# A change to a kernel

A Trainium2 kernel in raw Bass. Each change is traced through the code before it is run; then its result is given, and at the end why.

## The inputs

From the reference program:

~~~python
kernel_name = 'mk_adj_preln_d2_adj_r2_4b70e5'
_drawn_inputs = setup_inputs
def setup_inputs(seed: int=0):
    np.random.seed(seed)
    _w = jnp.asarray
    def _rec_inputs():
        import jax
        import jax.numpy as jnp
        _gk = jax.random.key(seed)
        x = -0.0002928 + 1 * jax.random.normal(jax.random.fold_in(_gk, 1), (4096, 256), jnp.float32)
        _a = jax.random.bernoulli(jax.random.fold_in(_gk, 2), 0.00390625, (4096, 4096))
        _a = jnp.logical_or(_a, jnp.swapaxes(_a, -1, -2))
        _a = jnp.logical_or(_a, jnp.eye(4096, dtype=bool))
        adj = _a
        return (x, adj)
    x, adj = _rec_inputs()
    def _L0_gnn_setup():
        import jax, jax.numpy as jnp
        import numpy as np
        N = 4096
        D_IN = 256
        D_HID = 512
        D_OUT = 256
        N_NEIGHS = 16
        key = jax.random.key(seed)
        k1, k2, k3 = jax.random.split(key, 3)
        x = jax.random.normal(k1, (N, D_IN), dtype=jnp.float32)
        rows = jnp.arange(N)[:, None]
        cols = (rows + 1 + jnp.arange(N_NEIGHS)[None, :]) % N
        fake_edge_mask = jnp.zeros((N, N), dtype=jnp.bool_).at[rows, cols].set(True)
        real_edge_mask = jnp.zeros((N, N), dtype=jnp.bool_)
        W1 = jax.random.normal(k2, (D_IN, D_HID), dtype=jnp.float32) * (1.0 / np.sqrt(D_IN))
        b1 = jnp.zeros((D_HID,), dtype=jnp.float32)
        W2 = jax.random.normal(k3, (D_HID, D_OUT), dtype=jnp.float32) * (1.0 / np.sqrt(D_HID))
        b2 = jnp.zeros((D_OUT,), dtype=jnp.float32)
        return {'x': x, 'real_edge_mask': real_edge_mask, 'fake_edge_mask': fake_edge_mask, 'W1': W1, 'b1': b1, 'W2': W2, 'b2': b2}
    _L0_gnn_all = _L0_gnn_setup()
    _L0_gnn_in = {k: v for k, v in _L0_gnn_all.items() if k in ('W1', 'b1', 'W2', 'b2')}
    del _L0_gnn_all
    def _L1_gnn_setup():
        import jax, jax.numpy as jnp
        import numpy as np
        N = 4096
        D = 256
        NEG = -1e+30
        key = jax.random.key(seed)
        ks = jax.random.split(key, 5)
        neuron_states = jax.random.normal(ks[0], (N, D), dtype=jnp.float32)
        adjacency = jax.random.bernoulli(ks[1], 0.05, (N, N))
        Wq = jax.random.normal(ks[2], (D, D), dtype=jnp.float32) / np.sqrt(D)
        Wk = jax.random.normal(ks[3], (D, D), dtype=jnp.float32) / np.sqrt(D)
        Wv = jax.random.normal(ks[4], (D, D), dtype=jnp.float32) / np.sqrt(D)
        return {'neuron_states': neuron_states, 'adjacency': adjacency, 'Wq': Wq, 'Wk': Wk, 'Wv': Wv}
    _L1_gnn_all = _L1_gnn_setup()
    _L1_gnn_in = {k: v for k, v in _L1_gnn_all.items() if k in ('Wq', 'Wk', 'Wv')}
    del _L1_gnn_all
    return {'x': x, 'adj': adj, 'L0_gnn_W1': _L0_gnn_in['W1'], 'L0_gnn_b1': _L0_gnn_in['b1'], 'L0_gnn_W2': _L0_gnn_in['W2'], 'L0_gnn_b2': _L0_gnn_in['b2'], 'L1_gnn_Wq': _L1_gnn_in['Wq'], 'L1_gnn_Wk': _L1_gnn_in['Wk'], 'L1_gnn_Wv': _L1_gnn_in['Wv']}
def setup_inputs(seed=0):
    import zlib
    import numpy as np
    out = dict(_drawn_inputs(seed))
    spreads = {'L0_gnn_b1': (0.0, 0.1), 'L0_gnn_b2': (0.0, 0.1)}
    factors = {}
    for name, (base, spread) in spreads.items():
        noise = np.random.default_rng([zlib.crc32(name.encode()), seed]).standard_normal(out[name].shape)
        drawn = base * np.exp(spread * noise) if base else spread * noise
        out[name] = jnp.asarray(drawn.astype(out[name].dtype))
    for name, factor in factors.items():
        out[name] = (out[name] * factor).astype(out[name].dtype)
    return out
~~~

## The kernel

This version passes the check below. Parts that the changes do not touch are left out, as marked.

~~~python
import math
from contextlib import ExitStack
import concourse.bass as bass
from concourse import mybir
F32, F16, U8 = mybir.dt.float32, mybir.dt.float16, mybir.dt.uint8
I32, U32 = mybir.dt.int32, mybir.dt.uint32
ALU, ACT, AX = mybir.AluOpType, mybir.ActivationFunctionType, mybir.AxisListType
P = 128
N, D, HID = 4096, 256, 512
CH = 512
NC = N // CH
KT = N // P
TC = CH // P
DH = D // P
HB = HID // P
GR = 4
GW = N // GR
NW = GW // 128
NEIGH = 16
PAIRS = N // 2
EPS = 1e-5
SCAN_AT = [2, 5, 7, 16]
TR_H2_AT = [20, 23]
EARLY = 2
FIRST_SCAN_AT = [12, 16, 22, 28]
H_SCALE = 2048.0
P_SCALE = 16384.0
NEG = -1.0e30
NEG_FLOOR = -5.0e29
TINY = 1e-30
ST_RING, X_RING, QK_RING = 8, 8, 2
AHEAD = 2
LAG = 5
V_W = D + 2
class Chain:
    def __init__(self, engine, sem, per):
        self.engine, self.sem, self.per = engine, sem, per
    def begin(self, chunk):
        self.chunk, self.n = chunk, 0
    def then(self, instruction):
        instruction.then_inc(self.sem, 1)
        self.n += 1
        self.engine.wait_ge(self.sem, self.chunk * self.per + self.n)
    def end(self):
        assert self.n == self.per, (self.n, self.per)
def build(nc, x, adj, w1, b1, w2, b2, wq, wk, wv, out):
    x2_dram = nc.dram_tensor("x2_scratch", (N, D), F32, kind="Internal").ap()
    h_dram = nc.dram_tensor("h_scratch", (N, 2 * D), F16, kind="Internal").ap()
    with ExitStack() as ctx:
        mem = Memory(nc, ctx)
        sync0, pool0, vector0, scalar0, tensor0 = layer0(nc, mem, x, adj, w1, b1, w2, b2, wq, wk, wv, h_dram, x2_dram)
        sync1, pool1, vector1, scalar1, tensor1 = layer1(nc, mem, adj, x2_dram, out)
        block = ctx.enter_context(nc.Block())
        @block.sync
        def _(sp):
            sync1(sp, sync0(sp))
        @block.gpsimd
        def _(pool):
            pool0(pool)
            pool1(pool)
        @block.vector
        def _(dve):
            vector1(dve, vector0(dve))
        @block.scalar
        def _(act):
            scalar1(act, scalar0(act))
        @block.tensor
        def _(pe):
            tensor1(pe, tensor0(pe))
class Memory:
    BIG, SMALL = 64 * 1024, 52 * 1024
    def __init__(self, nc, ctx):
        self.nc, self.ctx = nc, ctx
        self.h2t = self.sb("h2t", [P, DH, 2, N], F16)
        self.v_hi = self.sb("v_hi", [P, KT, V_W], F16)
        self.v_lo = self.sb("v_lo", [P, KT, D], F16)
        self.ident = self.sb("ident", [P, P], F32)
        self.ones = self.sb("ones", [P, P], F32)
        self.ident16 = self.sb("ident16", [P, P], F16)
        self.a_sp = self.sb("a_sp", [P, DH, 2, D], F16)
        self.exp_scale = self.sb("exp_scale", [P, 1], F32)
        self.wvt = self.sb("wvt", [P, DH, D], F32)
        self.big = self.sb("big", [P, self.BIG], U8)
        self.small = self.sb("small", [P, self.SMALL], U8)
        self.adj_pair = self.sb("adj_pair", [P, 2, N], U8)
        self.rows_a = self.sb("rows_a", [P, TC, D], F32)
        self.rows_b = self.sb("rows_b", [P, TC, D], F32)
        self.rows_c = self.sb("rows_c", [P, TC, D], F32)
        self.banks = ctx.enter_context(nc.psum_tensor("banks", [P, 8, CH], F32))
    def sb(self, name, shape, dt):
        return self.ctx.enter_context(self.nc.sbuf_tensor(name, shape, dt))
    def sem(self, name):
        return self.ctx.enter_context(self.nc.semaphore(name))
class Cut:
    def __init__(self, place):
        self.place, self.at = place, 0
    def __call__(self, shape, dt):
        size = {F32: 4, F16: 2, U8: 1, mybir.dt.int8: 1}[dt] * math.prod(shape)
        part = self.place[:, self.at:self.at + size].bitcast(dt)
        self.at += size
        names = "abcd"[:len(shape)]
        return part.rearrange(f"p ({' '.join(names)}) -> p {' '.join(names)}",
                              **dict(zip(names[1:], shape[1:]))) if len(shape) > 1 else part
def layer0(nc, mem, x, adj, w1, b1, w2, b2, wq, wk, wv, h_dram, x2_dram):
    sb, sem = mem.sb, mem.sem
    ident, ones, ident16 = mem.ident, mem.ones, mem.ident16
    h2t, v_hi, v_lo = mem.h2t, mem.v_hi, mem.v_lo
    a_sp, exp_scale, wvt = mem.a_sp, mem.exp_scale, mem.wvt
    cut = Cut(mem.big)
    h_j = cut([KT, 2, D], F16)
    adj_t = cut([NW, CH, 4], U8)
    adj_blk = cut([CH // 32, GW], U8)
    assert cut.at == mem.BIG
    cut = Cut(mem.small)
    st = cut([ST_RING, CH], F16)
    act_t = cut([HB, CH], F32)
    w1_sb = cut([DH, HID], F32)
    w2_sb = cut([HB, D], F32)
    cum = cut([2, PAIRS], F16)
    hid_t = cut([DH, CH], F32)
    h_nat = cut([TC, 2, D], F16)
    sign_out = cut([PAIRS], mybir.dt.int8)
    thr_diag = cut([TC, P], F32)
    thr_b = cut([CH], F32)
    h_16 = cut([2, D], F16)[0:NEIGH, :, :]
    fill_t = cut([CH], F16)[0:NEIGH, :]
    h2_st = cut([2, TC, D], F16)
    assert cut.at <= mem.SMALL
    adj_nat = mem.adj_pair
    x_in, x2_sb, h32 = mem.rows_a, mem.rows_b, mem.rows_c
    b1_sb = sb("b1_sb", [P, HB], F32)
    b2_b = sb("b2_b", [P, D], F32)
    sixteen_i = sb("sixteen_i", [P, P], F16)
    j_col = sb("j_col", [P, KT], F32)
    half_col = sb("half_col", [P, 2], F32)
    acc = sb("acc", [P, TC, 2], F32)
    thr = sb("thr", [P, 3, TC], F32)
    fill_na = sb("fill_na", [P, TC, NEIGH], F16)
    fill_run = sb("fill_run", [P, TC, NEIGH], F16)
    fill_need = sb("fill_need", [P, TC], F32)
    sixteen = sb("sixteen", [P, 1], F32)
    pool_pad = sb("pool_pad", [P, 1], F32)
    fill = sb("fill", [P, TC, NEIGH], F16)
    stats = sb("stats", [P, TC, 6], F32)
    mv = sb("mv", [P, TC, 2], F32)
    rs = sb("rs", [P, TC, 2], F32)
    var = sb("var", [P, TC], F32)
    wait_pad = sb("wait_pad", [P, 1], F32)
    std = sb("std", [P, TC], F32)
    inv = sb("inv", [P, TC, 2], F32)
    x_all = h2t[:, :, :, :].rearrange("p h s n -> p (h s n)").bitcast(F32).rearrange("p (k m) -> p k m", k=KT)
    scratch = v_lo[:, :, :].rearrange("p k m -> p (k m)").bitcast(F32)
    def part(at, width):
        return scratch[:, at * KT:(at + width) * KT].rearrange("p (t n) -> p t n", n=width)
    ln1_set = (part(0, 6), part(6, 2), part(8, 1)[:, :, 0], part(9, 1)[:, :, 0], part(10, 2), part(12, 2))
    ln2_set = (stats, mv, var[:, :], std[:, :], inv, rs)
    wq_sb, wk_sb, wv_sb, a_f = (act_t[:, i, :].rearrange("p (h d) -> p h d", h=DH) for i in range(4))
    b2_sb = hid_t[0:1, 0, 0:D]
    j_int = hid_t[:, 1, 0:KT].bitcast(I32)
    a_abs = sb("a_abs", [P, 4], F32)
    sc = sb("sc", [1, 4], F32)
    res_ps = mem.banks[:, 0:2, :]
    hid_ps = mem.banks[:, 2:4, :]
    mlp_ps = mem.banks[:, 4:6, :].rearrange("p b (t d) -> p (b t) d", d=D)
    thr_ps = mem.banks[:, 6, :]
    tr_ps = mem.banks[:, 7, :].bitcast(F16).rearrange("p (s n) -> p s n", s=2)
    a_ps = mem.banks[:, 2, :].rearrange("p (h d) -> p h d", h=DH)
    wvt_ps = mem.banks[:, 3, :].rearrange("p (h d) -> p h d", h=DH)
    m_ps = mem.banks[:, 4, 0:P + 1]
    b2_ps = mem.banks[:, 5, 0:D]
    w_loaded = sem("mlp_weights_loaded")
    x_loaded = [sem(f"x_loaded{i}") for i in range(2)]
    qkv_loaded, shared_consts, zeroed = sem("qkv_loaded"), sem("shared_consts"), sem("zeroed")
    a_copied = sem("a_copied")
    a_done, wvt_done, b2_done, row_done, bc_done = sem("a_done"), sem("wvt_done"), sem("b2_done"), sem("row_done"), sem("bc_done")
    max_ready, scale_ready, setup_chain, setup_done, b2_ready = sem("a_max_ready"), sem("scale_ready"), sem("setup_chain"), sem("setup_done"), sem("b2_ready")
    xin_biased = sem("xin_biased")
    consts = sem("l0_consts")
    pool_chain = sem("l0_pool_chain")
    h_scaled, h_hi_done, h_lo_done, h_stored = sem("h_scaled"), sem("h_hi_done"), sem("h_lo_done"), sem("h_stored")
    h_relu, h16_loaded, ln_ready = sem("h_relu"), sem("h16_loaded"), sem("ln_ready")
    ln1_chain, prep_chain, ln2_chain = sem("ln1_chain"), sem("prep_chain"), sem("ln2_chain")
    nat_loaded = [sem(f"nat_loaded{i}") for i in range(2)]
    blk_loaded, scanned, transposed, counted = sem("blk_loaded"), sem("scanned"), sem("transposed"), sem("counted")
    tile_read, diag_ready, need_ready = sem("tile_read"), sem("diag_ready"), sem("need_ready")
    thr_done, fill_tr_done, thr_copied, fill_copied = sem("thr_done"), sem("fill_tr_done"), sem("thr_copied"), sem("fill_copied")
    st_ready, st_used, hnat_loaded, res_done = sem("st_ready"), sem("st_used"), sem("hnat_loaded"), sem("res_done")
    hid_in_ready, hid_done, act_ready, mlp_done = sem("hid_in_ready"), sem("hid_done"), sem("act_ready"), sem("mlp_done")
    xin_loaded, x2_added, x2_stored = sem("xin_loaded"), sem("x2_added"), sem("x2_stored")
    std1_done, std2_done, var2_ready = sem("std1_done"), sem("std2_done"), sem("var2_ready")
    ln2_ready, h2_relu, h2_hi, h2_lo = sem("ln2_ready"), sem("h2_relu"), sem("h2_hi"), sem("h2_lo")
    h2_tr, h2_copied, v_stored = sem("h2_tr"), sem("h2_copied"), sem("v_stored")
    def rows(t, c):
        return t[bass.ds(c * CH, CH), :].rearrange("(t p) m -> p t m", p=P)
    def sync(sp):
        def load_nat(c, t):
            n = c * TC + t
            if not (isinstance(c, int) and n < 2):
                sp.wait_ge(scanned, n - 1)
                sp.wait_ge(tile_read, n - 1)
            sp.dma_start(adj_nat[:, t % 2, :], adj[bass.ds(c * CH + t * P, P), :]).then_inc(nat_loaded[t % 2], 16)
        def load_blk(c):
            if not (isinstance(c, int) and c == 0):
                sp.wait_ge(transposed, c)
            for g in range(GR):
                src = adj[bass.ds(c * CH, CH), g * GW:(g + 1) * GW].rearrange("(i c) m -> c i m", c=32)
                sp.dma_start(adj_blk[32 * g:32 * (g + 1), :, :], src).then_inc(blk_loaded, 16)
        load_nat(0, 0)
        load_nat(0, 1)
        HW = NW // 2
        def in_k_order(t, half, g, m):
            return t[g * GW + half * HW * P:g * GW + (half + 1) * HW * P, :]\
                .rearrange("(w r b) m -> r w (b m)", r=32, b=4)
        for half in range(2):
            for g in range(GR):
                sp.dma_start(x_all[32 * g:32 * (g + 1), 16 * half:16 * (half + 1), :]
                             .rearrange("p (w b) m -> p w (b m)", b=4), in_k_order(x, half, g, D))\
                    .then_inc(x_loaded[half], 16)
            if half == 0:
                load_nat(0, 2)
                load_nat(0, 3)
        load_blk(0)
        for dst, src in ((wq_sb, wq), (wk_sb, wk), (wv_sb, wv)):
            sp.dma_start(dst, src.rearrange("(o p) d -> p o d", p=P)).then_inc(qkv_loaded, 16)
        sp.dma_start(b1_sb[:, :], b1.rearrange("(o p) -> p o", p=P), allow_slow_non_contiguous=True).then_inc(w_loaded, 16)
        sp.dma_start(b2_sb, b2.rearrange("(a n) -> a n", a=1)).then_inc(w_loaded, 16)
        sp.dma_start(w1_sb, w1.rearrange("(o p) n -> p o n", p=P)).then_inc(w_loaded, 16)
        sp.dma_start(w2_sb, w2.rearrange("(o p) n -> p o n", p=P)).then_inc(w_loaded, 16)
        load_nat(1, 0)
        load_nat(1, 1)
        load_blk(1)
        def store_h(half):
            sp.wait_ge(h_hi_done, HW * (half + 1))
            sp.wait_ge(h_lo_done, HW * (half + 1))
            for g in range(GR):
                sp.dma_start(in_k_order(h_dram, half, g, 2 * D), h_j[32 * g:32 * (g + 1), 16 * half:16 * (half + 1), :, :]
                             .rearrange("p (w b) s m -> p w (b s m)", b=4)).then_inc(h_stored, 16)
# ... lines 238 to 262 left out
        def finish_rows(c):
            sp.wait_ge(x2_added, c + 1)
            sp.dma_start(rows(x2_dram, c), x2_sb[:, :, :]).then_inc(x2_stored, 16)
        def store_values(c):
            sp.wait_ge(h2_hi, c + 1)
            sp.wait_ge(h2_lo, c + 1)
            sp.dma_start(v_hi[:, bass.ds(c * TC, TC), 0:D], h2_st[:, 0, :, :]).then_inc(v_stored, 16)
            sp.dma_start(v_lo[:, bass.ds(c * TC, TC), :], h2_st[:, 1, :, :]).then_inc(v_stored, 16)
# ... lines 271 to 276 left out
        def adjacency_read():
            sp.wait_ge(scanned, TC * NC)
            sp.wait_ge(tile_read, TC * NC)
        def values_stored():
            store_values(NC - 1)
            sp.wait_ge(x2_stored, 16 * NC)
            sp.wait_ge(v_stored, 32 * NC)
# ... lines 284 to 305 left out
        def falses(c, t):
            pool.wait_ge(nat_loaded[t % 2], 16 * (c * 2 + t // 2 + 1))
            if t == 0 and not (isinstance(c, int) and c == 0):
                pool.wait_ge(diag_ready, c)
            if not (isinstance(c, int) and c == 0 and t == 0):
                pool.wait_ge(tile_read, TC * c + t)
            nc.gpsimd.tensor_tensor(pool_pad[:, :], sixteen[:, :], sixteen[:, :], ALU.subtract)
            nc.gpsimd.tensor_copy(fill_na[:, t, :], adj_nat[:, t % 2, 0:NEIGH]).then_inc(tile_read, 1)
        def need(c, t):
            pool.wait_ge(scanned, TC * c + t + 1)
            nc.gpsimd.tensor_tensor(fill_need[:, t:t + 1], sixteen[:, :], cum[:, t % 2, PAIRS - 1:PAIRS],
                                    ALU.subtract).then_inc(need_ready, 1)
        def ln2_low(c):
            pool.wait_ge(h2_hi, c + 1)
            if not (isinstance(c, int) and c == 0):
                pool.wait_ge(v_stored, 32 * c)
                pool.wait_ge(h2_tr, 2 * c)
            nc.gpsimd.tensor_tensor(h2_st[:, 1, :, :], h32[:, :, :], h2_st[:, 0, :, :], ALU.subtract)\
                .then_inc(h2_lo, 1)
        def bias_rows(c):
            pool.wait_ge(xin_loaded, 16 * (c + 1))
            for t in range(TC):
                nc.gpsimd.tensor_tensor(x_in[:, t, :], x_in[:, t, :], b2_b[:, :], ALU.add).then_inc(xin_biased, 1)
        def h_low(w):
            k = slice(4 * w, 4 * (w + 1))
            pool.wait_ge(h_hi_done, w + 1)
            nc.gpsimd.tensor_tensor(h_j[:, k, 1, :], x_all[:, k, :], h_j[:, k, 0, :], ALU.subtract)\
                .then_inc(h_lo_done, 1)
        def chunk(c, more=True):
            if more:
                for t in range(TC - 1):
                    falses(c + 1, t)
                    need(c + 1, t)
            bias_rows(c)
            if more:
                falses(c + 1, TC - 1)
            ln2_low(c - 1)
            if more:
                need(c + 1, TC - 1)
# ... lines 345 to 371 left out
        def row_stats(src, stats, tiles):
            for t in tiles:
                last = nc.vector.bn_stats(stats[:, t, :], src[:, t, :])
            return last
        def row_var(last, chain, ready, at, tiles):
            stats, mv, var = at[0:3]
            chain.then(last)
            nc.vector.memset(wait_pad[:, :], 0.0)
            for t in range(tiles):
                last = nc.vector.bn_aggr(mv[:, t, :], stats[:, t, :])
            chain.then(last)
            nc.vector.tensor_single_scalar(var, mv[:, :, 1], EPS, ALU.add).then_inc(ready, 1)
        def row_scale(chain, done, before, at):
            mv, var, std, inv, rs = at[1:]
            dve.wait_ge(done, before)
            chain.then(nc.vector.reciprocal(inv[:, :, 0], std))
            chain.then(nc.vector.tensor_tensor(inv[:, :, 1], inv[:, :, 0], inv[:, :, 0], ALU.mult))
            chain.then(nc.vector.scalar_tensor_tensor(inv[:, :, 1], inv[:, :, 1], -0.5 * H_SCALE, var,
                                                      ALU.mult, ALU.mult))
            chain.then(nc.vector.scalar_tensor_tensor(rs[:, :, 0], inv[:, :, 1], 1.5 * H_SCALE, inv[:, :, 0],
                                                      ALU.add, ALU.mult))
            return nc.vector.scalar_tensor_tensor(rs[:, :, 1], mv[:, :, 0], -1.0, rs[:, :, 0],
                                                  ALU.mult, ALU.mult)
        def scan_tile(c, t):
            n = c * TC + t
            dve.wait_ge(nat_loaded[t % 2], 16 * (c * 2 + t // 2 + 1))
            if not (isinstance(c, int) and n < 2):
                dve.wait_ge(counted, 2 * (n - 1))
                dve.wait_ge(need_ready, n - 1)
            pairs = adj_nat[:, t % 2, :].rearrange("p (n b) -> p n b", b=2)
            nc.vector.tensor_tensor_scan(cum[:, t % 2, :], pairs[:, :, 0], pairs[:, :, 1], 0.0,
                                         ALU.add, ALU.add).then_inc(scanned, 1)
        def transpose_chunk(c):
            dve.wait_ge(blk_loaded, 16 * GR * (c + 1))
            if not (isinstance(c, int) and c == 0):
                dve.wait_ge(st_ready, KT * c)
            src = adj_blk[:, :, :].bitcast(U32)
            dst = adj_t[:, :, :, :].rearrange("p w i b -> p (w i b)").bitcast(U32)\
                .rearrange("p (w i) -> p w i", w=NW)
            for i in range(CH // 32):
                last = nc.vector.transpose(dst[:, :, 32 * i:32 * (i + 1)],
                                           src[:, i, :].rearrange("p (w r) -> p w r", w=NW))
            last.then_inc(transposed, 1)
            dve.wait_ge(transposed, c + 1)
# ... lines 416 to 438 left out
        def select_tile(c, k):
            if not (isinstance(c, int) and c == 0 and k < ST_RING):
                dve.wait_ge(st_used, c * KT + k - ST_RING + 1)
            nc.vector.scalar_tensor_tensor(st[:, k % ST_RING, :], thr_b[:, :], j_col[:, k:k + 1],
                                           adj_t[:, k // 4, :, k % 4], ALU.is_ge, ALU.mult)\
                .then_inc(st_ready, 1)
        def ln2_stats(c):
            ln2.begin(c)
            dve.wait_ge(mlp_done, c + 1)
            dve.wait_ge(xin_biased, TC * (c + 1))
            if not (isinstance(c, int) and c == 0):
                dve.wait_ge(x2_stored, 16 * c)
            nc.vector.tensor_tensor(x2_sb[:, :, :], mlp_ps[:, :, :], x_in[:, :, :], ALU.add).then_inc(x2_added, 1)
            dve.wait_ge(x2_added, c + 1)
            if not (isinstance(c, int) and c == 0):
                dve.wait_ge(h2_relu, TC * c)
            row_var(row_stats(x2_sb, stats, range(TC)), ln2, var2_ready, ln2_set, TC)
        def ln2_scale(c):
            row_scale(ln2, std2_done, c + 1, ln2_set).then_inc(ln2_ready, 1)
            ln2.end()
# ... lines 459 to 485 left out
        def setup_max():
            dve.wait_ge(a_copied, 1)
            nc.vector.tensor_reduce(out=a_abs[:, 0:1], in_=a_f, axis=AX.XY, op=ALU.max,
                                    apply_absolute_value=True).then_inc(max_ready, 1)
        def setup_scale():
            dve.wait_ge(row_done, 1)
            setup.then(nc.vector.tensor_reduce(out=sc[0:1, 0:1], in_=m_ps[0:1, 0:P], axis=AX.X, op=ALU.max))
            setup.then(nc.vector.tensor_scalar(sc[0:1, 0:1], sc[0:1, 0:1], 2.0 ** -40, 1.0 / 128, ALU.max, ALU.mult))
            setup.then(nc.vector.reciprocal(sc[0:1, 1:2], sc[0:1, 0:1]))
            nc.vector.tensor_single_scalar(sc[0:1, 2:3].bitcast(U32), sc[0:1, 1:2].bitcast(U32), 0x7F800000,
                                           ALU.bitwise_and).then_inc(scale_ready, 1)
        def setup_split():
            dve.wait_ge(bc_done, 1)
            setup.then(nc.vector.tensor_copy(a_abs[:, 2:3], m_ps[:, P:P + 1]))
            setup.then(nc.vector.tensor_single_scalar(a_abs[:, 3:4], a_abs[:, 2:3], H_SCALE, ALU.mult))
            setup.then(nc.vector.reciprocal(exp_scale[:, :], a_abs[:, 3:4]))
            setup.then(nc.vector.tensor_scalar(a_sp[:, :, 0, :], a_f, a_abs[:, 2:3], None, ALU.mult))
            nc.vector.scalar_tensor_tensor(a_sp[:, :, 1, :], a_f, a_abs[:, 2:3], a_sp[:, :, 0, :],
                                           ALU.mult, ALU.subtract).then_inc(setup_done, 1)
            setup.end()
# ... lines 506 to 526 left out
        def relu_rows(src, done):
            for t in range(TC):
                nc.scalar.activation(h32[:, t, :], src[:, t, :], ACT.Relu, bias=rs[:, t, 1:2],
                                     scale=rs[:, t, 0:1]).then_inc(done, 1)
        def count_tile(c, t):
            act.wait_ge(scanned, c * TC + t + 1)
            if t == 0 and not (isinstance(c, int) and c == 0):
                act.wait_ge(diag_ready, c)
            for s in range(2):
                n = 2 * (c * TC + t) + s
                if not (isinstance(c, int) and n == 0):
                    act.wait_ge(counted, n)
                nc.scalar.activation(sign_out[:, :], cum[:, t % 2, :], ACT.Sign, bias=half_col[:, s:s + 1],
                                     scale=-1.0, accum_out=acc[:, t, s:s + 1]).then_inc(counted, 1)
        def copy_prep(c):
            act.wait_ge(thr_done, c + 1)
            nc.scalar.activation(thr_b[:, :], thr_ps[:, :], ACT.Copy).then_inc(thr_copied, 1)
            act.wait_ge(fill_tr_done, c + 1)
            nc.scalar.activation(fill_t[:, :], tr_ps[0:NEIGH, 0, :], ACT.Copy).then_inc(fill_copied, 1)
        def ln2_std(c):
            act.wait_ge(var2_ready, c + 1)
            nc.scalar.activation(std[:, :], var[:, :], ACT.Sqrt).then_inc(std2_done, 1)
        def ln2_rows(c):
            act.wait_ge(ln2_ready, c + 1)
            if not (isinstance(c, int) and c == 0):
                act.wait_ge(h2_lo, c)
            relu_rows(x2_sb, h2_relu)
            act.wait_ge(h2_relu, TC * (c + 1))
            if not (isinstance(c, int) and c == 0):
                act.wait_ge(v_stored, 32 * c)
                act.wait_ge(h2_tr, 2 * c)
            nc.scalar.activation(h2_st[:, 0, :, :], h32[:, :, :], ACT.Copy).then_inc(h2_hi, 1)
        def copy_h2t(c):
            for h in range(DH):
                act.wait_ge(h2_tr, DH * c + h + 1)
                nc.scalar.activation(h2t[:, h, :, bass.ds(c * CH, CH)], tr_ps[:, :, :], ACT.Copy)\
                    .then_inc(h2_copied, 1)
        def mlp_in(c):
            act.wait_ge(res_done, c + 1)
            if not (isinstance(c, int) and c == 0):
                act.wait_ge(hid_done, HB * c)
            nc.scalar.activation(hid_t[:, :, :], res_ps[:, :, :], ACT.Copy, scale=1.0 / (NEIGH * H_SCALE))\
                .then_inc(hid_in_ready, 1)
        def mlp_relu(c):
            for b in range(HB):
                act.wait_ge(hid_done, HB * c + b + 1)
                if b == 0 and not (isinstance(c, int) and c == 0):
                    act.wait_ge(mlp_done, c)
                nc.scalar.activation(act_t[:, b, :], hid_ps[:, b % 2, :], ACT.Relu, bias=b1_sb[:, b:b + 1])\
                    .then_inc(act_ready, 1)
# ... lines 577 to 638 left out
        def gather_tile(c, k):
            if isinstance(c, int) and c == 0 and k % 4 == 0:
                pe.wait_ge(h_lo_done, k // 4 + 1)
            pe.wait_ge(st_ready, c * KT + k + 1)
            for h in range(DH):
                for s in range(2):
                    last = nc.tensor.matmul(res_ps[:, h, :], h_j[:, k, s, h * P:(h + 1) * P],
                                            st[:, k % ST_RING, :], start=(k == 0 and s == 0), stop=False)
            last.then_inc(st_used, 1)
# ... lines 648 to 663 left out
        def mlp_up(c):
            if isinstance(c, int) and c == 0:
                pe.wait_ge(setup_done, 2)
            pe.wait_ge(hid_in_ready, c + 1)
            for b in range(HB):
                if not (isinstance(c, int) and c == 0 and b < 2):
                    pe.wait_ge(act_ready, HB * c + b - 1)
                for h in range(DH):
                    last = nc.tensor.matmul(hid_ps[:, b % 2, :], w1_sb[:, h, b * P:(b + 1) * P], hid_t[:, h, :],
                                            start=(h == 0), stop=(h == DH - 1))
                last.then_inc(hid_done, 1)
        def mlp_down(c):
            if not (isinstance(c, int) and c == 0):
                pe.wait_ge(x2_added, c)
            pe.wait_ge(act_ready, HB * (c + 1))
            for t in range(TC):
                for b in range(HB):
                    last = nc.tensor.matmul(mlp_ps[:, t, :], act_t[:, b, t * P:(t + 1) * P], w2_sb[:, b, :],
                                            start=(b == 0), stop=(b == HB - 1))
            last.then_inc(mlp_done, 1)
# ... lines 684 to 698 left out
        def last_chunk(c):
            return isinstance(c, int) and c == NC - 1
        def chunk(c):
            for k in range(EARLY, KT):
                gather_tile(c, k)
                if k in TR_H2_AT:
                    transpose_h2(c - 1, [TR_H2_AT.index(k)])
            gather_rest(c)
            prep_chunk(c + 1)
            mlp(c)
        def mlp(c):
            mlp_up(c)
            for k in range(EARLY):
                gather_tile(c + 1, k)
            mlp_down(c)
# ... lines 714 to 751 left out
        def h2_there():
            pe.wait_ge(h2_copied, DH * NC)
            pe.wait_ge(v_stored, 32 * NC)
        return (lambda: mlp_up(NC - 1)), (lambda: mlp_down(NC - 1)), (lambda: transpose_h2(NC - 1)), h2_there
    return sync, pool, vector, scalar, tensor
def layer1(nc, mem, adj, x2_dram, out):
# ... lines 758 to 761 left out
    KL = 4
# ... lines 763 to 785 left out
    TAIL_PS = [m_ps[1], m_ps[0]] + qk_ps
# ... lines 787 to 794 left out
    LOADS = KT // KL
    T_AT = [1, 7]
    TR_AT = [4, 8, 12, 16]
    PROJ_AT = [6, 10, 14, 18]
    LAST_TR_AT = [4, 11, 18, 25]
    LAST_PROJ_AT = [9, 16, 23, 30]
    def is0(c, n=0):
        return isinstance(c, int) and c <= n
    def sync(sp, finish):
        def load_adj(c, n, slot):
            if not (is0(c) and is0(n, 1)):
                sp.wait_ge(flipped, c * LOADS + n - 1)
            sp.dma_start(adj_m[:, slot, :, :], adj[bass.ds(n * (KL * P), KL * P), bass.ds(c * CH, CH)]
                         .rearrange("(k p) q -> p k q", p=P)).then_inc(adj_loaded[slot], 16)
        def load_chunk(c):
            with sp.Fori(0, LOADS // 2) as m:
                load_adj(c, m * 2, 0)
                load_adj(c, m * 2 + 1, 1)
        def load_x2(c):
            if not is0(c):
                sp.wait_ge(out_ready, TC * c)
            sp.dma_start(x2_in[:, :, :], x2_dram[bass.ds(c * CH, CH), :].rearrange("(t p) m -> p t m", p=P))\
                .then_inc(x2_loaded, 16)
        def store(c):
            sp.wait_ge(out_ready, TC * (c + 1))
            sp.dma_start(out[bass.ds(c * CH, CH), :].rearrange("(t p) m -> p t m", p=P), o_out[:, :, :])\
                .then_inc(out_stored, 16)
# ... lines 822 to 844 left out
        def low(c, k):
            slot = k % X_RING
            pool.wait_ge(p_hi_done, KT * c + k + 1)
            if not (is0(c) and k < X_RING):
                pool.wait_ge(pv_done, KT * c + k - X_RING + 1)
            nc.gpsimd.tensor_tensor(p_lo[:, slot, :], p_32[:, slot, :], p_hi[:, slot, :], ALU.subtract)\
                .then_inc(p_lo_done, 1)
# ... lines 852 to 856 left out
    def vector(dve, finish):
        rs_seq = Chain(dve, rs_chain, 1)
        def split_t(c, h):
            dve.wait_ge(t_rounded, DH * c + h + 1)
            nc.vector.tensor_tensor(t_next[:, h, 1, :], t_32[:, :], t_next[:, h, 0, :], ALU.subtract)\
                .then_inc(t_split, 1)
        def move_t(c):
            dve.wait_ge(t_split, DH * (c + 1))
            if not is0(c):
                dve.wait_ge(qk_done, KT * c)
            nc.vector.tensor_copy(t_q[:, :, :, :], t_next[:, :, :, :]).then_inc(t_moved, 1)
        def flip(c, n):
            dve.wait_ge(adj_loaded[n % 2], 16 * (LOADS // 2 * c + n // 2 + 1))
            if not (is0(c) and n < 2):
                dve.wait_ge(masked, KT * c + KL * (n - 1))
            nc.vector.tensor_single_scalar(
                not_adj[:, n % 2, :, :].rearrange("p k q -> p (k q)").bitcast(U32),
                adj_m[:, n % 2, :, :].rearrange("p k q -> p (k q)").bitcast(U32),
                0x01010101, ALU.bitwise_xor).then_inc(flipped, 1)
        def mask(c, k):
            if k % KL == 0:
                flip(c, k // KL)
                dve.wait_ge(flipped, LOADS * c + k // KL + 1)
            if not is0(c):
                dve.wait_ge(shifted, KT * (c - 1) + k + 1)
            dve.wait_ge(qk_done, KT * c + k + 1)
            nc.vector.scalar_tensor_tensor(s_all[:, k, :], not_adj[:, k // KL % 2, k % KL, :], NEG,
                                           qk_ps[k % QK_RING][:, :], ALU.mult, ALU.add).then_inc(masked, 1)
        def running_max(c, k):
            dve.wait_ge(masked, KT * c + k + 1)
            if not (is0(c) and k == 0):
                dve.wait_ge(maxed, KT * c + k)
            if k == 0:
                if not is0(c):
                    dve.wait_ge(max_tr, c)
                nc.vector.tensor_copy(s_max[:, :], s_all[:, 0, :]).then_inc(maxed, 1)
            else:
                nc.vector.tensor_tensor(s_max[:, :], s_max[:, :], s_all[:, k, :], ALU.max).then_inc(maxed, 1)
        def maxima(c):
            dve.wait_ge(max_tr, c + 1)
            nc.vector.tensor_reduce(out=max_col[:, :], in_=m_ps[0][:, :].rearrange("p (t k) -> p t k", t=TC),
                                    axis=AX.X, op=ALU.max).then_inc(max_red, 1)
            dve.wait_ge(max_red, 2 * c + 1)
            nc.vector.tensor_single_scalar(max_col[:, :], max_col[:, :], NEG_FLOOR, ALU.max).then_inc(max_red, 1)
            dve.wait_ge(max_red, 2 * c + 2)
            if not is0(c):
                dve.wait_ge(max_bc, c)
            for t in range(TC):
                nc.vector.tensor_scalar(max_diag[:, t, :], ident[:, :], max_col[:, t:t + 1], None, ALU.mult)\
                    .then_inc(max_dg, 1)
        def copy_max(c):
            dve.wait_ge(max_bc, c + 1)
            if not is0(c):
                dve.wait_ge(shifted, KT * c)
            nc.vector.tensor_copy(max_b[:, :], m_ps[0][:, :]).then_inc(max_ready, 1)
            dve.wait_ge(max_ready, c + 1)
        def shift(c, k):
            if not (is0(c) and k < X_RING):
                dve.wait_ge(p_lo_done, KT * c + k - X_RING + 1)
                dve.wait_ge(p_hi_done, KT * c + k - X_RING + 1)
            nc.vector.tensor_tensor(p_32[:, k % X_RING, :], s_all[:, k, :], max_b[:, :], ALU.subtract)\
                .then_inc(shifted, 1)
        def sums(c):
            dve.wait_ge(pv_done, KT * (c + 1))
            if not is0(c):
                dve.wait_ge(o_ready, TC * c)
            rs_seq.begin(c)
            for t in range(TC):
                last = nc.vector.tensor_single_scalar(r_sum[:, t, 0:1], pv_ps[t][:, D:D + 1], TINY, ALU.max)
            rs_seq.then(last)
            nc.vector.reciprocal(r_sum[:, :, 1], r_sum[:, :, 0]).then_inc(rs_ready, 1)
            rs_seq.end()
        def add_x2(c, t, bank=m_ps[1]):
            dve.wait_ge(proj_done, TC * c + t + 1)
            if t == 0:
                dve.wait_ge(x2_loaded, 16 * (c + 1))
                if not is0(c):
                    dve.wait_ge(out_stored, 16 * c)
            nc.vector.tensor_tensor(o_out[:, t, :], bank[:, D:2 * D], x2_in[:, t, :], ALU.add)\
                .then_inc(out_ready, 1)
        def chunk(c, first=False, more=True, more2=True):
            for k in range(AHEAD):
                shift(c, k)
            for k in range(KT):
                if more:
                    mask(c + 1, k)
                if k + AHEAD < KT:
                    shift(c, k + AHEAD)
                if more:
                    running_max(c + 1, k)
# ... lines 947 to 984 left out
        def round_t(c, h):
            act.wait_ge(t_done, DH * c + h + 1)
            if not (is0(c) and h == 0):
                act.wait_ge(t_split, DH * c + h)
            nc.scalar.activation(t_32[:, :], m_ps[0][:, :], ACT.Copy, scale=1.0 / H_SCALE)\
                .then_inc(t_copied, 1)
            act.wait_ge(t_copied, DH * c + h + 1)
            if not is0(c) and h == 0:
                act.wait_ge(t_moved, c)
            nc.scalar.activation(t_next[:, h, 0, :], t_32[:, :], ACT.Copy).then_inc(t_rounded, 1)
        def exps(c, k):
            act.wait_ge(shifted, KT * c + k + 1)
            slot = k % X_RING
            nc.scalar.activation(p_32[:, slot, :], p_32[:, slot, :], ACT.Exp, bias=exp_bias[:, :],
                                 scale=exp_scale[:, :])\
                .then_inc(exped, 1)
            act.wait_ge(exped, KT * c + k + 1)
            if not (is0(c) and k < X_RING):
                act.wait_ge(pv_done, KT * c + k - X_RING + 1)
            nc.scalar.activation(p_hi[:, slot, :], p_32[:, slot, :], ACT.Copy)\
                .then_inc(p_hi_done, 1)
        def evacuate(c):
            act.wait_ge(rs_ready, c + 1)
            if not is0(c):
                act.wait_ge(o_tr, TC * c)
            for t in range(TC):
                nc.scalar.activation(o_n[:, t, :], pv_ps[t][:, 0:D], ACT.Copy, scale=r_sum[:, t, 1:2])\
                    .then_inc(o_ready, 1)
        def copy_ot(c, t, bank=m_ps[1]):
            act.wait_ge(o_tr, TC * c + t + 1)
            if bank is m_ps[1] and not (is0(c) and t == 0):
                act.wait_ge(proj_done, TC * c + t)
            nc.scalar.activation(o_t[:, t, :, :], bank[:, 0:D].rearrange("p (h q) -> p h q", h=DH), ACT.Copy)\
                .then_inc(o_copied, 1)
        def chunk(c, first=False, more=True, more2=True):
            tr_at = TR_AT if more else LAST_TR_AT
            for k in range(KT):
                exps(c, k)
                if not first and k == 0:
                    evacuate(c - 1)
                if more2 and k - 1 in T_AT:
                    round_t(c + 2, T_AT.index(k - 1))
                if not first and k - 1 in tr_at:
                    copy_ot(c - 1, tr_at.index(k - 1))
# ... lines 1029 to 1046 left out
    def tensor(pe, finish):
        def t_product(c, h):
            if not (is0(c) and h == 0):
                pe.wait_ge(t_copied, DH * c + h)
            if not is0(c, 1):
                pe.wait_ge(max_ready, c - 1)
            n = 0
            for o in range(DH):
                for s, u in ((0, 0), (0, 1), (1, 0)):
                    last = nc.tensor.matmul(m_ps[0][:, :], a_sp[:, o, s, h * P:(h + 1) * P],
                                            h2t[:, o, u, bass.ds(c * CH, CH)], start=(n == 0), stop=(n == 5))
                    n += 1
            last.then_inc(t_done, 1)
        def scores(c, k):
            if k == 0:
                pe.wait_ge(t_moved, c + 1)
            if not (is0(c) and k < QK_RING):
                pe.wait_ge(masked, KT * c + k - QK_RING + 1)
            n = 0
            for h in range(DH):
                for s, u in ((0, 0), (0, 1), (1, 0)):
                    last = nc.tensor.matmul(qk_ps[k % QK_RING][:, :], h2t[:, h, s, k * P:(k + 1) * P],
                                            t_q[:, h, u, :], start=(n == 0), stop=(n == 5))
                    n += 1
            last.then_inc(qk_done, 1)
# ... lines 1072 to 1085 left out
        def transpose_max(c):
            pe.wait_ge(maxed, KT * (c + 1))
            if not (isinstance(c, int) and c == NC - 1):
                pe.wait_ge(t_copied, DH * (c + 2))
            for t in range(TC):
                last = nc.tensor.transpose(m_ps[0][:, t * P:(t + 1) * P], s_max[:, t * P:(t + 1) * P], ident[:, :])
            last.then_inc(max_tr, 1)
        def spread_max(c):
            pe.wait_ge(max_dg, TC * (c + 1))
            for t in range(TC):
                last = nc.tensor.matmul(m_ps[0][:, t * P:(t + 1) * P], ones[:, :], max_diag[:, t, :],
                                        start=True, stop=True)
            last.then_inc(max_bc, 1)
        def transpose_o(c, t, bank=m_ps[1]):
            pe.wait_ge(o_ready, TC * c + t + 1)
            if bank is m_ps[1] and not (is0(c) and t == 0):
                pe.wait_ge(out_ready, TC * c + t)
            for h in range(DH):
                last = nc.tensor.transpose(bank[:, h * P:(h + 1) * P], o_n[:, t, h * P:(h + 1) * P], ident[:, :])
            last.then_inc(o_tr, 1)
        def project(c, t, bank=m_ps[1]):
            pe.wait_ge(o_copied, TC * c + t + 1)
            for h in range(DH):
                last = nc.tensor.matmul(bank[:, D:2 * D], o_t[:, t, h, :], wvt[:, h, :],
                                        start=(h == 0), stop=(h == DH - 1))
            last.then_inc(proj_done, 1)
        def chunk(c, first=False, more=True, more2=True):
            for k in range(KT):
                if more and not (first and k < 2):
                    scores(c + 1, k)
                if more2 and k in T_AT:
                    t_product(c + 2, T_AT.index(k))
                if k >= LAG:
                    values(c, k - LAG)
                tr_at, proj_at = (TR_AT, PROJ_AT) if more else (LAST_TR_AT, LAST_PROJ_AT)
                if not first and k in tr_at:
                    transpose_o(c - 1, tr_at.index(k))
                if not first and k in proj_at:
                    project(c - 1, proj_at.index(k))
            for k in range(KT - LAG, KT):
                if more and k == KT - LAG + 1:
                    transpose_max(c + 1)
                if more and k == KT - LAG + 3:
                    spread_max(c + 1)
                values(c, k)
# ... lines 1131 to 1158 left out
_INS = ["x", "adj", "L0_gnn_W1", "L0_gnn_b1", "L0_gnn_W2", "L0_gnn_b2", "L1_gnn_Wq", "L1_gnn_Wk", "L1_gnn_Wv"]
def kernel(**inputs):
# ... lines 1161 to 1166 left out
    for name in _INS:
# ... lines 1168 to 1171 left out
        args.append(nc.dram_tensor(f"in_{name}", a.shape, _mybir.dt.from_np(a.dtype), kind="ExternalInput").ap())
    out = nc.dram_tensor("out_x", (4096, 256), _mybir.dt.float32, kind="ExternalOutput").ap()
# ... lines 1174 to 1178 left out
~~~

## The check

Each version is built for the chip and then run in the instruction-level simulator with its race detector on. The run must end, and the outputs must be finite and agree with the reference within bounds. A version can fail by a data race, a semaphore race, a deadlock, NaN or inf, wrong values, a read of memory that it has not written, or a refusal by the build. The simulator fills memory that was never written with NaN and refuses most reads of bytes that still belong to an earlier tile. The race detector takes semaphore waits and drains, with what follows from them, as order. Queue order serves between TensorE's matmuls and transposes, except in the row-tile case below; on another engine it does not order a compute instruction's write after an earlier compute instruction's read, whatever the distance. It also counts as data races, when nothing orders them, two engines on one PSUM bank and 32-partition quadrant, reads included; two matmuls from different row tiles of one tiling mode into one bank and quadrant; and two Pool instructions in which different Q7 cores both read or both write the same 16 partitions, the cores being counted from each operand's start partition. A wait on an engine's compute instruction covers its earlier compute instructions. Most reads of SBUF or PSUM bytes last written under another tensor's name are refused, padding included.

## Change 1, to the kernel above

~~~diff
--- before.py
+++ after.py
@@ -29,8 +29,8 @@
 NEG_FLOOR = -5.0e29
 TINY = 1e-30
 ST_RING, X_RING, QK_RING = 8, 8, 2
-AHEAD = 2
-LAG = 5
+AHEAD = 3
+LAG = 4
 V_W = D + 2
 class Chain:
     def __init__(self, engine, sem, per):
~~~

### Trace

1. The diff is one hunk with two constants.
 - `AHEAD` goes from 2 to 3. It is used in layer 1's Vector `chunk`: `for k in range(AHEAD)` and `shift(c, k + AHEAD)`. It touches `p_32` slots, `s_all`, `shifted`, `p_lo_done` and `p_hi_done`.
 - `LAG` goes from 5 to 4. It is used in layer 1's TensorE `chunk`: `values(c, k - LAG)`, the tail range, and the tests `KT - LAG + 1` and `KT - LAG + 3`. It touches the pv banks, `pv_done`, and the placement of `transpose_max` and `spread_max`. No shape changes.

2. Is every tile still shifted exactly once? The opening loop shifts 0, 1, 2. Iteration 0 shifts 3, iteration 14 shifts 17, and iteration 28 shifts 31. Iterations 29 to 31 skip because `k + AHEAD < KT` is false. That is 32 increments of `shifted` per chunk, in tile order, so all counts of the form `KT * c + k + 1` keep their meaning.

3. Can an earlier shift overwrite a live `p_32` slot? X_RING is 8. Shift 8 now comes at iteration 5 and writes slot 0. It waits for `p_lo_done` and `p_hi_done` at `KT*c + 1`, so tile 0's last readers on Pool and ScalarE have completed. For c > 0, shift 2 waits for `KT*c - 5`, which covers the previous chunk's tile 26, the last user of slot 2. Those two waits carry the distance, not `AHEAD`.

4. Does `mask(c+1, k)` overwrite `s_all[:, k, :]` before it is shifted? `mask` waits for `shifted` at `KT*c + k + 1`. Shift k is queued before mask k for any positive `AHEAD`, so the wait is satisfiable and orders the write after the read. The value of `max_b` is held too: `copy_max` waits for `shifted` at `KT*c`.

5. Run values by hand: k = 4 issues tile 0, k = 16 issues tile 12, and k = 31 issues tile 27. The tail range is 28 to 31. All 32 tiles appear once and in order. At k = 29 `transpose_max` is issued, and at k = 31 `spread_max` is issued, before values 31. Both equality tests are hit inside the range.

6. Does TensorE block on something that needs its own later work? At k = 4 scores(c+1, 4) comes first, then values tile 0. That tile's exponent needs shift 0, queued before any mask. At k = 16, values 12 needs shift 12 from Vector iteration 9; mask 9 needs scores 9, already issued. Shift 12 needs low/high tile 4, and for these c > 0 tiles reuse of the p slots needs the previous chunk's values only. Shift 31, at iteration 28, needs tile 23's low part, whose slot reuse needs `pv_done` for tile 15. No cycle.

7. Does the tail close? `transpose_max(c+1)` needs all 32 maxima, hence scores 31 (issued at k = 31 of the main loop) and shift 31, which needs only tile 23. `spread_max` needs `max_dg`, produced by `maxima` after `max_tr`. `sums(c)` needs values 31, which follows. The former constants placed these at 28 and 30, also before the last values, so `sums` cannot validly precede `maxima`.

8. Values tile 0 now starts at k = 4, ahead of `transpose_o(c-1, 0)` in the same iteration; formerly it came after. Could that transpose's wait, `o_ready` at `TC*c + 1` in the new chunk's numbering minus one chunk, have been protecting the pv banks? It covers only the evacuation of bank t = 0, while tile 0 presumably writes all four banks, so it could not protect the other three. The body of `values` is left out, so its own wait is not visible.

9. Is that evacuation reachable? `evacuate(c-1)` follows `exps(c, 0)` and needs shift 0 and `sums(c-1)`. The place of `sums` is in omitted Vector lines. Vector can run through mask 4 before TensorE passes k = 4, and the slot waits of shift 8 (iteration 5) are for tile 0's high and low parts, which do not need the evacuation.

10. Other interleavings: ScalarE's `copy_ot` follows exps 5, needing shift 5 at iteration 2. `project` at k = 6 now follows values 2, needing exps 2, earlier on ScalarE. `round_t` after exps 8 needs `t_product` at k = 7, which precedes values 3. All close.

11. Forecast: a pass. The riskiest access is the earlier shift into a reused `p_32` slot, closed by `dve.wait_ge(p_lo_done, KT * c + k - X_RING + 1)` with its `p_hi_done` twin. The residual risk is the unseen wait in `values` for the earlier pv start.

Verdict before the run: it passes the check (chance of passing: 90 in 100).

### Result

The version passed the check.

## Why change 1 passed

A near version deadlocked:

~~~text
DeadlockException: Deadlock detected!
simulate(): machine quiescent with 6 timeline(s) still parked — deadlock:
  The program has branches, so an instruction said to be still to come may never run.
  Core 0: DVE is stuck at I-2064 (EventSemaphore, just before kernel.py:911): max_bc (Sem179) is 1 and must be >= 2. Everything found on this core that adds to it has run; PE I-5414 (Matmult, kernel.py:1096) is the last in program order.
[cut]
~~~

From that version to this one:

~~~diff
--- before.py
+++ after.py
@@ -30,6 +30,6 @@
 TINY = 1e-30
 ST_RING, X_RING, QK_RING = 8, 8, 2
-AHEAD = 2
-LAG = 3
+AHEAD = 3
+LAG = 4
 V_W = D + 2
 class Chain:
~~~

The place that could most easily have broken is the TensorE tail in layer 1. `spread_max(c + 1)` is issued only when `k == KT - LAG + 3` comes up inside `for k in range(KT - LAG, KT)`. The code's rule is that an equality test in a bounded loop fires only if the range holds that value.

With `LAG = 4` the range is 28 to 31. `transpose_max` goes out at 29 and `spread_max` at 31, the last trip, so `max_bc` still gets its increment each time.

With `LAG = 3` the range is 29 to 31 and the test asks for 32. `spread_max` is never issued from that loop. The message fits: DVE waits in `copy_max`, likely at `dve.wait_ge(max_bc, c + 1)`, for a value of 2. `max_bc` is 1, and everything found that adds to it has run. The single increment likely comes from a first-chunk call outside this loop, in lines left out.

`AHEAD = 3` is held by `dve.wait_ge(p_lo_done, KT * c + k - X_RING + 1)` and its `p_hi_done` twin. Shift 8 comes at iteration 5 and waits for tile 0's last readers of slot 0.

On a chip. No chip run of this version is shown, and a pass in the simulator leaves that open.

The trace in hindsight. The forecast was right. Step 5 decided it: it ran the tail range 28 to 31 and put `spread_max` at 31, inside it.

Step 7 holds. With `LAG = 5`, `KT - LAG + 1` is 28 and `KT - LAG + 3` is 30, as it says; mask 31 of chunk c+1 waits for `shifted`, and shift 31 needs only tile 23, by both `p_lo_done` and `p_hi_done`.



Steps 8 and 9 rest on the omitted body of `values` and the omitted place of `sums`; step 8 says "presumably". The pass settles both for the simulator.

To carry over. When a constant sets both a loop's range and an equality test inside it, compute the value tested against the last trip; here `LAG` must be at least 4 for `spread_max` to be issued.
